# A change to a kernel

A Trainium2 kernel in raw Bass. Each change is traced through the code before it is run; then its result is given, and at the end why.

## The inputs

From the reference program:

~~~python
kernel_name = 'mk_rec_standalone_d1_rec_r8_3a41ec'
~~~

The reference program's inputs, by name, type and shape:

~~~text
r_x: float32 [512, 32, 128]
r_noise: float32 [512, 32, 8]
L0_rec_ln1_w: float32 [128]
L0_rec_ln1_b: float32 [128]
L0_rec_ln2_w: float32 [128]
L0_rec_ln2_b: float32 [128]
L0_rec_Wq: float32 [4, 128, 32]
L0_rec_Wk: float32 [4, 128, 32]
L0_rec_Wv: float32 [4, 128, 32]
L0_rec_Wo: float32 [128, 128]
L0_rec_bo: float32 [128]
L0_rec_Wr: float32 [128, 8]
L0_rec_br: float32 [8]
L0_rec_Wn: float32 [128, 8]
L0_rec_bn: float32 [8]
L0_rec_Wsk: float32 [128, 1]
L0_rec_bsk: float32 [1]
L0_rec_W1: float32 [8, 128, 512]
L0_rec_b1: float32 [8, 512]
L0_rec_W2: float32 [8, 512, 128]
L0_rec_b2: float32 [8, 128]
~~~

## The kernel

This version passes the check below. Parts that the changes do not touch are left out, as marked.

~~~python
from contextlib import ExitStack
import concourse.bass as bass
from concourse import mybir
ALU = mybir.AluOpType
ACT = mybir.ActivationFunctionType
AX = mybir.AxisListType
F32 = mybir.dt.float32
F32R = mybir.dt.float32r
BF16 = mybir.dt.bfloat16
U32 = mybir.dt.uint32
P = 128
EPS = 1e-5
NEG = -1e30
def wait(eng, sem, value):
    if not (isinstance(value, int) and value <= 0):
        eng.wait_ge(sem, value)
def build(nc, x, noise, ln1_w, ln1_b, ln2_w, ln2_b, Wq, Wk, Wv, Wo, bo, Wr, br, Wn, bn, Wsk, bsk,
          W1, b1, W2, b2, out):
    B, T, C = x.shape
    H, _, HS = Wq.shape
    E, _, HF = W1.shape
    K = 2
    N = B * T
    J = 4
    G = J * P
    NG = N // G
    NB = P // T
    CH = HF // P
    MG = K * N // G + E
    ER = N + G
    RW = 132
    LW = 96
    NL = 2 * E + 1
    FAR = 1 << 24
    BLANKS = 5
    SCALE = float(C) ** -0.5
# ... lines 37 to 40 left out
    rows = nc.dram_tensor("expert_rows", [E * ER + BLANKS * G, RW], F32, kind="Internal").ap()
    results = nc.dram_tensor("expert_results", [K * N, C], F32, kind="Internal").ap()
    results_t = results.rearrange("(n p k) c -> p n k c", k=K, p=P)
    wsplit1 = nc.dram_tensor("split_weights1", [E * P, 2 * HF + CH], F32, kind="Internal").ap()
    wsplit2 = nc.dram_tensor("split_weights2", [E * P, 2 * HF + 1], F32, kind="Internal").ap()
    ctx = ExitStack()
    with ctx:
        def sb(name, shape, dt=F32):
            return ctx.enter_context(nc.sbuf_tensor(name, shape, dt))
        def sem(name):
            return ctx.enter_context(nc.semaphore(name))
        ident = sb("ident", [P, P])
        before = sb("before", [P, P], BF16)
        ones = sb("ones", [P, P], BF16)
# ... lines 55 to 69 left out
        norm1 = sb("norm1", [C, 2])
        norm2 = sb("norm2", [C, 2])
        one = sb("one", [P, 1])
        xres = sb("xres", [P, N // P, C])
        noise_sb = sb("noise_sb", [P, N // P, E])
        gates = sb("gates", [P, N // P, K])
        keep = sb("keep", [P, N // P])
        gdiff = sb("gdiff", [P, N // P])
        gexp = sb("gexp", [P, N // P])
        gden = sb("gden", [P, N // P])
        gfirst = sb("gfirst", [P, N // P])
        gsecond = sb("gsecond", [P, N // P])
        fill = sb("fill", [P, E + 1])
        stats = sb("stats", [P, 2, J, 6])
        moments = sb("moments", [P, 2, J, 2])
        var_eps = sb("var_eps", [P, 2, J])
        log_var = sb("log_var", [P, 2, J])
        rstd0 = sb("rstd0", [P, 2, J])
        newt_a = sb("newt_a", [P, 2, J])
        newt_b = sb("newt_b", [P, 2, J])
        rstd = sb("rstd", [P, 2, J])
        shift = sb("shift", [P, 2, J])
# ... lines 92 to 109 left out
        spl = sb("spl", [P, J, E])
        nsp = sb("nsp", [P, J, E])
        noisy = sb("noisy", [P, J, E])
        top = sb("top", [P, J, 8])
        top_i = sb("top_i", [P, J, 8], U32)
        top_f = sb("top_f", [P, K, J])
        hot = sb("hot", [P, K, J, E + 1])
        hot_any = sb("hot_any", [P, J, E + 1], BF16)
        rowno = sb("rowno", [P, J, E + 1])
        rowhot = sb("rowhot", [P, K, J, E + 1])
        rows_of = sb("rows_of", [P, 2, K * J], U32)
        token = sb("token", [P, K, J])
# ... lines 122 to 139 left out
        fill_u = sb("fill_u", [P, E], U32)
        region_no = sb("region_no", [P, E])
        count = sb("count", [P, E])
# ... lines 143 to 163 left out
        ps = ctx.enter_context(nc.psum_tensor("ps", [P, 8, 512], F32))
        s_x_in0 = sem("x_in0")
        s_x_in1 = sem("x_in1")
        s_qkv_in = sem("qkv_in")
        s_consts_in = sem("consts_in")
# ... lines 169 to 178 left out
        s_noise_in = sem("noise_in")
# ... lines 180 to 194 left out
        s_norm = sem("norm")
        s_norm_log = sem("norm_log")
        s_norm_r0 = sem("norm_r0")
        s_z1 = sem("z1_made")
        s_z2 = sem("z2_made")
        s_z1T_made = sem("z1T_made")
        s_hT_made = sem("hT_made")
# ... lines 202 to 222 left out
        s_route = sem("route")
        s_noise_abs = sem("noise_abs")
        s_noise_exp = sem("noise_exp")
        s_noise_log = sem("noise_log")
        s_rank_made = sem("rank_made")
        s_token_next = sem("token_next")
        s_pay_made = sem("pay_made")
        s_word_made = sem("word_made")
        s_sent0 = sem("sent0")
        s_sent1 = sem("sent1")
        s_table = sem("table")
        s_fill_u = sem("fill_u")
        s_gate_exp = sem("gate_exp")
        s_gate = sem("gate")
        s_pads_out = sem("pads_out")
        s_zeros_set = sem("zeros_set")
        s_results_zeroed = sem("results_zeroed")
# ... lines 240 to 283 left out
        res_out = [s_res_out0, s_res_out1, s_res_out2, s_res_out3]
        f_in, f_out = [s_f_in0, s_f_in1, s_f_in2, s_f_in3], [s_f_out0, s_f_out1, s_f_out2, s_f_out3]
        Y_BANKS = (4, 7)
        NORM = 7
        ROUTE = 14
        E1 = E + 1
        BIAS = 6
        SENT = 16 * K * J
        QKV = 16 * 5
        CONSTS = 16 * 6
        TABLE = 16
        pay_u = pay[:].bitcast(U32)
        blank_u = blank[:].bitcast(U32)
        def pair(n, par, per):
            if isinstance(n, int):
                return (n // 2) * per
            return n * (per // 2) - par * (per // 2)
        def quad(n, slot, per):
            if isinstance(n, int):
                return (n // 4) * per
            return n * (per // 4) - slot * (per // 4)
        def blocks(eng, body):
            eng.wait_ge(s_table, TABLE)
            used = eng.value_load(blocks_more[0:1, 0:1], min_val=0, max_val=MG - 4) + 4
            for i in range(4):
                body(i, i)
            with eng.Fori(4, MG - 3, 4) as i:
                with eng.If(i < used):
                    for d in range(4):
                        body(i + d, d)
            return used
        def tiles(a, n):
            return a[:, bass.ds(n * J, J), :]
        def tile(a, n, j):
            return a[:, bass.ds(n * J + j, 1), :]
        def pipeline(eng, step):
            for t in range(-2, 5):
                step(t, t % 2)
            with eng.Fori(5, NG - 4, 2) as t:
                step(t, 1)
                step(t + 1, 0)
            for t in range(NG - 3, NG + 3):
                step(t, t % 2)
        def apart(eng, *waits):
            known = [(q, v if isinstance(v, int) else eng.to_reg(v)) for q, v in waits]
            if not all(isinstance(v, int) for _, v in known):
                eng.wait_ge(s_pool_consts, 1)
            for q, v in known:
                wait(eng, q, v)
        def live(n):
            return not isinstance(n, int) or 0 <= n < NG
        def splits(t):
            return (2 * (t + 2), 2 * (t + 2) + 1) if isinstance(t, int) and t < 2 else ()
        def has(i):
            return not isinstance(i, int) or i >= 0
        def upto(n):
            return min(n, NG) if isinstance(n, int) else n
# ... lines 341 to 343 left out
            def load_x(n, par):
                apart(sp, (s_z1, n - 1))
                sp.dma_start(tiles(xres, n), xt[:, bass.ds(n * J, J), :]).then_inc(x_in[par], 16)
            def zero_results(n):
                sp.dma_start(results[bass.ds(n * K * G, K * G), :].rearrange("(p r) c -> p r c", p=P),
                             zeros[:].unsqueeze(1).to_broadcast([P, K * J, C])).then_inc(s_results_zeroed, 16)
            def load_raw(e):
                slot = e % 4
                wait(sp, s_cut_low, e - 3)
                sp.dma_start(raws[slot][:, 0:HF], W1[e]).then_inc(raw_in[slot], 16)
                sp.dma_start(raws[slot][:, HF:2 * HF].rearrange("p (k c) -> p k c", c=C),
                             W2[e].rearrange("(k p) c -> p k c", p=P)).then_inc(raw_in[slot], 16)
            def store_cut(e):
                sp.wait_ge(s_cut_low, e + 1)
                for w, split in enumerate((wsplit1, wsplit2)):
                    sp.dma_start(split[e * P:(e + 1) * P, 0:2 * HF], wcut[e % 4][:, w].bitcast(F32)
                                 ).then_inc(cut_out[e % 4], 16)
# ... lines 361 to 428 left out
            def load_block(i, slot):
                row = sp.value_load(rows_at[0:1, bass.ds(i, 1)], min_val=0, max_val=E * ER + (BLANKS - 1) * G)
                at = sp.value_load(weights_at[0:1, bass.ds(i, 1)], min_val=0, max_val=(E - 1) * P)
                apart(sp, (s_x32_made, i - 3),
                          (s_words_kept, i - 3))
                sp.dma_start(xg[slot], rows[bass.ds(row, G), :].rearrange("(p j) c -> p j c", j=J)
                             ).then_inc(e_in[slot], 16)
                apart(sp, (s_yT_made, i - 3))
                sp.dma_start(w1x[:, slot].bitcast(F32), wsplit1[bass.ds(at, P), :]).then_inc(w1_in[slot], 16)
                sp.dma_start(w2x[:, slot].bitcast(F32), wsplit2[bass.ds(at, P), :]).then_inc(w2_in[slot], 16)
# ... lines 439 to 441 left out
            def load_results(n, slot):
                apart(sp, (s_f_made, n - 3))
                sp.dma_start(yin[slot], results_t[:, bass.ds(n * J, J), :, :]).then_inc(f_in[slot], 16)
# ... lines 445 to 450 left out
        def _(pe):
            def transposes(to, of, ready):
                for j in range(J):
                    m = nc.tensor.transpose(to[:, j * P:(j + 1) * P], of[:, j], ident[:])
                m.then_inc(ready, 1)
            def step(t, par):
# ... lines 457 to 503 left out
                    m.then_inc(s_o_made, 1)
                n = t - 3
                if live(n):
                    pe.wait_ge(s_route, n * ROUTE + 10)
                    wait(pe, s_route, n * ROUTE)
                    for j in range(J):
                        rank = ps[:, 7, 384 + j * E1:384 + (j + 1) * E1]
                        nc.tensor.matmul(rank, before[:], hot_any[:, j, :], start=True, stop=(j == 0))
                        for i in range(j):
                            nc.tensor.matmul(rank, ones[:], hot_any[:, i, :], start=False, stop=(i == j - 1))
                    for j in range(J):
                        m = nc.tensor.matmul(ps[:, 7, 384 + J * E1:384 + (J + 1) * E1], ones[:], hot_any[:, j, :],
                                             start=(j == 0), stop=(j == J - 1))
# ... lines 517 to 543 left out
                n = t - 2
                if live(n):
                    pe.wait_ge(s_nT_made, n + 1)
                    wait(pe, s_route, n * ROUTE - 2)
                    nc.tensor.matmul(ps[:, 7, 0:J * LW].rearrange("p (j l) -> p j l", j=J), ones[:],
                                     bias3[:, 0:LW].unsqueeze(1).to_broadcast([P, J, LW]),
                                     start=True, stop=False)
# ... lines 551 to 556 left out
            def rows_in(i, slot):
                pe.wait_ge(e_in[slot], quad(i, slot, 16) + 16)
                wait(pe, s_x32_made, i)
                transposes(ps[:, 5, :], xg[slot][:, :, 0:C], s_xgT_made)
            def rows_out(i):
                wait(pe, s_yT_made, i + 1)
                wait(pe, s_yrow_copied, i)
                transposes(ps[:, 6, :], yT[:].rearrange("c (j p) -> c j p", j=J), s_yrow_made)
            def first_layer(i, slot, c):
                par = slot % 2
                w_hi = w1x[:, slot, c * P:(c + 1) * P]
                w_lo = w1x[:, slot, HF + c * P:HF + (c + 1) * P]
                if c == 0:
                    pe.wait_ge(s_x_lo, i + 1)
                    pe.wait_ge(w1_in[slot], quad(i, slot, 16) + 16)
                wait(pe, s_h_hi, (i - 1) * CH + c + 1)
                nc.tensor.matmul(ps[:, c, :], w_hi, xhi[:, par], start=True, stop=False)
                nc.tensor.matmul(ps[:, c, :], w_hi, xlo[:, par], start=False, stop=False)
                nc.tensor.matmul(ps[:, c, :], w_lo, xhi[:, par], start=False, stop=True).then_inc(s_h_made, 1)
            def second_layer(i, slot, c):
                w_hi = w2x[:, slot, c * P:(c + 1) * P]
                w_lo = w2x[:, slot, HF + c * P:HF + (c + 1) * P]
                if c == 0:
                    pe.wait_ge(w2_in[slot], quad(i, slot, 16) + 16)
                    wait(pe, s_yT_made, i - 1)
                pe.wait_ge(s_h_lo, i * CH + c + 1)
                bank = Y_BANKS[slot % 2]
                nc.tensor.matmul(ps[:, bank, :], w_hi, hhi[:, c], start=(c == 0), stop=False)
                nc.tensor.matmul(ps[:, bank, :], w_lo, hhi[:, c], start=False, stop=False)
                nc.tensor.matmul(ps[:, bank, :], w_hi, hlo[:, c], start=False, stop=(c == CH - 1)).then_inc(s_y_part, 1)
            def experts(i, slot):
                for c in range(CH):
                    if has(i - 1):
                        second_layer(i - 1, (slot - 1) % 4, c)
                    first_layer(i, slot, c)
                    if c == 0 and has(i - 2):
                        rows_out(i - 2)
                    if c == 1:
                        rows_in(i + 1, (slot + 1) % 4)
# ... lines 596 to 606 left out
        def _(act):
            def norm_rows(z, which, n):
                for j in range(J):
                    m = nc.scalar.activation(z[:, j:j + 1], tile(xres, n, j), ACT.Identity,
                                             bias=shift[:, which, j:j + 1], scale=rstd[:, which, j:j + 1])
                return m
            def step(t, par):
                odd = 1 - par
                n = t - 3
                if live(n):
                    act.wait_ge(s_logits_made, n + 1)
                    logit = ps[:, 7, 0:J * LW].rearrange("p (j l) -> p j l", j=J)
                    nc.scalar.activation(nabs[:], logit[:, :, E:2 * E], ACT.Abs).then_inc(s_noise_abs, 1)
                    act.wait_ge(s_noise_abs, n + 1)
                    nc.scalar.activation(nexp[:], nabs[:], ACT.Exp, scale=-1.0).then_inc(s_noise_exp, 1)
                    act.wait_ge(s_noise_exp, n + 1)
                    nc.scalar.activation(nlog[:], nexp[:], ACT.Ln, bias=one[:]).then_inc(s_noise_log, 1)
                n = t + 1
                if live(n):
                    act.wait_ge(s_z1T_made, n + 1)
                    wait(act, s_v_made, n)
                    if isinstance(n, int) and n == 0:
                        act.wait_ge(s_qkv_in, QKV)
                    nc.scalar.activation(hT[:], ps[:, 4, :], ACT.Identity, bias=norm1[:, 1:2],
                                         scale=norm1[:, 0:1]).then_inc(s_hT_made, 1)
                which = slice(0 if live(t + 2) else 1, 2 if live(t - 2) else 1)
                if live(t + 2) or live(t - 2):
                    act.wait_ge(s_norm, (t + 2) * NORM + 3)
                    nc.scalar.activation(log_var[:, which], var_eps[:, which], ACT.Ln).then_inc(s_norm_log, 1)
                    act.wait_ge(s_norm_log, t + 3)
                    nc.scalar.activation(rstd0[:, which], log_var[:, which], ACT.Exp, scale=-0.5).then_inc(s_norm_r0, 1)
                n = t + 2
                if live(n):
                    act.wait_ge(s_norm, (t + 3) * NORM)
                    wait(act, s_z1T_made, n - 1)
                    norm_rows(z1[:, par], 0, n).then_inc(s_z1, 1)
# ... lines 643 to 668 left out
                if live(n):
                    act.wait_ge(s_z2T_made, n + 1)
                    wait(act, s_logits_made, n)
                    if isinstance(n, int) and n == 0:
                        act.wait_ge(s_consts_in, CONSTS)
                    nc.scalar.activation(nT[:], ps[:, 6, :], ACT.Identity, bias=norm2[:, 1:2],
                                         scale=norm2[:, 0:1]).then_inc(s_nT_made, 1)
                n = t + 1
                if live(n):
# ... lines 678 to 682 left out
                if live(n):
                    wait(act, sent[par], pair(n, par, SENT))
                    if isinstance(n, int) and n == 0:
                        act.wait_ge(s_pay_zeroed, 1)
                    nc.scalar.activation(pay[:, par, :, :, 0:C], z2[:, par].unsqueeze(1).to_broadcast([P, K, J, C]),
                                         ACT.Copy).then_inc(s_pay_made, 1)
                for e in splits(t):
                    slot = e % 4
                    act.wait_ge(raw_in[slot], 32 * (e // 4 + 1))
                    wait(act, cut_out[slot], 32 * (e // 4))
# ... lines 693 to 695 left out
            act.wait_ge(s_pool_consts, 1)
            pipeline(nc.scalar, step)
            act.wait_ge(s_route, NG * ROUTE)
            nc.scalar.activation(gexp[:], gdiff[:], ACT.Exp).then_inc(s_gate_exp, 1)
            def affine_rows(i):
                act.wait_ge(s_xgT_made, i + 1)
                wait(act, s_x_lo, i)
                nc.scalar.activation(x32[:], ps[:, 5, :], ACT.Identity, bias=norm2[:, 1:2],
                                     scale=norm2[:, 0:1]).then_inc(s_x32_made, 1)
            def experts(i, slot):
                for c in range(CH):
                    act.wait_ge(s_h_made, i * CH + c + 1)
                    wait(act, s_h_lo, i * CH + c - 1)
                    b1_c = w1x[:, slot, 2 * HF + c:2 * HF + c + 1].bitcast(F32)
                    nc.scalar.activation(h32[:, c % 2], ps[:, c, :], ACT.Relu, bias=b1_c).then_inc(s_h32_made, 1)
                    wait(act, s_y_part, (i - 1) * CH + c + 1)
                    nc.scalar.activation(hhi[:, c], ps[:, c, :], ACT.Relu, bias=b1_c).then_inc(s_h_hi, 1)
                    if c == 1:
                        affine_rows(i + 1)
            affine_rows(0)
            blocks(nc.scalar, experts)
            def store(n, slot):
                act.wait_ge(s_f_made, n + 1)
                act.dma_start(out_t[:, bass.ds(n * J, J), :], fin[slot]).then_inc(f_out[slot], 16)
# ... lines 720 to 724 left out
        @block.vector
        def _(dve):
            ev = nc.vector
            def make_masks():
                dve.wait_ge(s_pool_consts, 1)
                ev.tensor_reduce(causal[:], in_batch[:].rearrange("p b u -> p u b"), AX.X, ALU.add).then_inc(s_causal_made, 1)
                dve.wait_ge(s_causal_made, 1)
                ev.tensor_copy(mask16[:], causal[:].unsqueeze(1).to_broadcast([P, J, T])).then_inc(s_mask16, 1)
                ev.tensor_copy(ident16[:], ident[:]).then_inc(s_mask16, 1)
            def cut_biases():
                dve.wait_ge(s_biases_in, 16 * 4)
                ev.tensor_copy(bias_h[:], bias_f[:]).then_inc(s_bias_cut, 1)
                dve.wait_ge(s_bias_cut, 1)
                ev.tensor_copy(bias3[0:1], bias_h[0:1]).then_inc(s_bias_cut, 1)
                ev.tensor_tensor(bias_r[:], bias_f[:], bias_h[:], ALU.subtract).then_inc(s_bias_cut, 1)
                dve.wait_ge(s_bias_cut, 3)
                ev.tensor_copy(bias_h[:], bias_r[:]).then_inc(s_bias_cut, 1)
                dve.wait_ge(s_bias_cut, 4)
                ev.tensor_copy(bias3[32:33], bias_h[32:33]).then_inc(s_bias_cut, 1)
                ev.tensor_tensor(bias3[64:65], bias_r[64:65], bias_h[64:65], ALU.subtract).then_inc(s_bias_cut, 1)
            def step(t, par):
# ... lines 746 to 754 left out
                if norms:
# ... lines 756 to 766 left out
                    for w, n in norms:
                        for j in range(J):
                            m = ev.bn_aggr(moments[:, w, j], stats[:, w, j])
                    m.then_inc(s_norm, 1)
                if norms:
                    dve.wait_ge(s_norm, base + 2)
                    ev.tensor_scalar(var_eps[:, which], moments[:, which, :, 1], EPS, None, ALU.add).then_inc(s_norm, 1)
                if isinstance(t, int) and t == -2:
                    make_masks()
                if isinstance(t, int) and t == -1:
                    cut_biases()
                n = t - 3
                if live(n):
                    logit = ps[:, 7, 0:J * LW].rearrange("p (j l) -> p j l", j=J)
                    dve.wait_ge(s_noise_log, n + 1)
                    ev.tensor_scalar(keep[:, bass.ds(n * J, J)], logit[:, :, 2 * E], 0.0, None,
                                     ALU.is_le).then_inc(s_route, 1)
                    if isinstance(n, int) and n == 0:
                        dve.wait_ge(s_noise_in, 16)
                    ev.scalar_tensor_tensor(spl[:], logit[:, :, E:2 * E], 0.0, nlog[:], ALU.max,
                                            ALU.add).then_inc(s_route, 1)
                    dve.wait_ge(s_route, n * ROUTE + 2)
                    ev.tensor_tensor(nsp[:], spl[:], tiles(noise_sb, n), ALU.mult).then_inc(s_route, 1)
                    dve.wait_ge(s_route, n * ROUTE + 3)
                    ev.tensor_tensor(noisy[:], nsp[:], logit[:, :, 0:E], ALU.add).then_inc(s_route, 1)
                if norms:
                    dve.wait_ge(s_norm_r0, t + 3)
                    ev.tensor_tensor(newt_a[:, which], rstd0[:, which], rstd0[:, which], ALU.mult).then_inc(s_norm, 1)
                    dve.wait_ge(s_norm, base + 4)
                    ev.scalar_tensor_tensor(newt_b[:, which], newt_a[:, which], -0.5, var_eps[:, which], ALU.mult,
                                            ALU.mult).then_inc(s_norm, 1)
                    dve.wait_ge(s_norm, base + 5)
                    ev.scalar_tensor_tensor(rstd[:, which], newt_b[:, which], 1.5, rstd0[:, which], ALU.add,
                                            ALU.mult).then_inc(s_norm, 1)
                    dve.wait_ge(s_norm, base + 6)
                    ev.scalar_tensor_tensor(shift[:, which], moments[:, which, :, 0], -1.0, rstd[:, which], ALU.mult,
                                            ALU.mult).then_inc(s_norm, 1)
                n = t
                if live(n):
# ... lines 806 to 810 left out
                    ev.tensor_tensor(sc_m[:], sc, smax[:].unsqueeze(3).to_broadcast([P, H, J, T]),
                                     ALU.subtract).then_inc(s_s_less, 1)
                n = t - 3
                if live(n):
                    apart(dve, (s_route, n * ROUTE + 4))
                    for j in range(J):
                        m = ev.max(top[:, j], noisy[:, j])
                    m.then_inc(s_route, 1)
                    apart(dve, (s_route, n * ROUTE + 5))
                    for j in range(J):
                        m = ev.max_index(top_i[:, j], top[:, j], noisy[:, j])
                    m.then_inc(s_route, 1)
                    ev.tensor_tensor(gdiff[:, bass.ds(n * J, J)], top[:, :, 1], top[:, :, 0],
                                     ALU.subtract).then_inc(s_route, 1)
                    dve.wait_ge(s_route, n * ROUTE + 6)
                    ev.scalar_tensor_tensor(top_f[:], top_i[:, :, 0:K].rearrange("p j k -> p k j"), 1.0,
                                            keep[:, bass.ds(n * J, J)].unsqueeze(1).to_broadcast([P, K, J]),
                                            ALU.add, ALU.mult).then_inc(s_route, 1)
                    dve.wait_ge(s_route, n * ROUTE + 8)
                    ev.tensor_tensor(hot[:].rearrange("p k j e -> p (k j) e"),
                                     top_f[:].rearrange("p k j -> p (k j)").unsqueeze(2).to_broadcast([P, K * J, E1]),
                                     expert_no[:].unsqueeze(1).to_broadcast([P, K * J, E1]),
                                     ALU.is_equal).then_inc(s_route, 1)
                    dve.wait_ge(s_route, n * ROUTE + 9)
                    wait(dve, s_rank_made, n)
                    ev.tensor_tensor(hot_any[:], hot[:, 0], hot[:, 1], ALU.add).then_inc(s_route, 1)
                n = t
                if live(n):
                    dve.wait_ge(s_exp_made, n + 1)
                    ev.tensor_reduce(psum_row[:], probs[:], AX.X, ALU.add).then_inc(s_p_sum, 1)
                n = t - 3
                if live(n):
                    dve.wait_ge(s_rank_made, n + 1)
                    ev.tensor_tensor(rowno[:], ps[:, 7, 384:384 + J * E1].rearrange("p (j e) -> p j e", e=E1),
                                     fill[:].unsqueeze(1).to_broadcast([P, J, E1]), ALU.add).then_inc(s_route, 1)
                n = t
                if live(n):
                    dve.wait_ge(s_p_sum, n + 1)
                    ev.reciprocal(prec[:], psum_row[:]).then_inc(s_p_inv, 1)
                n = t - 3
                if live(n):
                    dve.wait_ge(s_route, n * ROUTE + 11)
                    ev.tensor_tensor(fill[:], fill[:], ps[:, 7, 384 + J * E1:384 + (J + 1) * E1],
                                     ALU.add).then_inc(s_route, 1)
                    ev.tensor_tensor(rowhot[:], hot[:], rowno[:].unsqueeze(1).to_broadcast([P, K, J, E1]),
                                     ALU.mult).then_inc(s_route, 1)
                n = t
                if live(n):
                    dve.wait_ge(s_p_inv, n + 1)
                    ev.tensor_tensor(pn[:], probs[:], prec[:].unsqueeze(3).to_broadcast([P, H, J, T]),
                                     ALU.mult).then_inc(s_p_norm, 1)
                n = t - 3
                if live(n):
                    dve.wait_ge(s_route, n * ROUTE + 13)
                    wait(dve, sent[odd], pair(n, odd, SENT))
                    with nc.allow_low_precision(reason="whole numbers below 2**24 + 1"):
                        ev.tensor_reduce(rows_of[:, odd].rearrange("p (k j) -> p k j", k=K), rowhot[:], AX.X,
# ... lines 868 to 873 left out
                                 pn[:].rearrange("p h j t -> p (h j t)")).then_inc(s_pT_made, 1)
            pipeline(nc.vector, step)
            dve.wait_ge(s_route, NG * ROUTE)
            ev.tensor_copy(fill_u[:], fill[:, 1:E1]).then_inc(s_fill_u, 1)
            ev.tensor_tensor(count[:], fill[:, 1:E1], region_no[:], ALU.subtract).then_inc(s_table, 1)
            dve.wait_ge(s_table, 1)
            ev.tensor_tensor(over[:], count[:].unsqueeze(2).to_broadcast([P, E, NG]),
                             steps512[:].unsqueeze(1).to_broadcast([P, E, NG]), ALU.is_gt).then_inc(s_table, 1)
            dve.wait_ge(s_table, 2)
            ev.tensor_reduce(blocks_of[:], over[:], AX.X, ALU.add).then_inc(s_table, 1)
# ... lines 884 to 907 left out
            ev.tensor_scalar(fours_sum[:], fours_sum[:], 1.0, 4.0, ALU.max, ALU.mult).then_inc(s_table, 1)
            dve.wait_ge(s_table, 15)
            ev.tensor_scalar(blocks_more[:], fours_sum[:], -4.0, None, ALU.add).then_inc(s_table, 1)
            dve.wait_ge(s_gate_exp, 1)
            ev.tensor_scalar(gden[:], gexp[:], 1.0, None, ALU.add).then_inc(s_gate, 1)
            dve.wait_ge(s_gate, 1)
            ev.reciprocal(gfirst[:], gden[:]).then_inc(s_gate, 1)
            dve.wait_ge(s_gate, 2)
            ev.tensor_tensor(gates[:, :, 0], gfirst[:], keep[:], ALU.mult).then_inc(s_gate, 1)
            ev.tensor_tensor(gsecond[:], gexp[:], gfirst[:], ALU.mult).then_inc(s_gate, 1)
            dve.wait_ge(s_gate, 4)
            ev.tensor_tensor(gates[:, :, 1], gsecond[:], keep[:], ALU.mult).then_inc(s_gate, 1)
            dve.wait_ge(s_gate, 5)
            def split_rows(i, par):
                dve.wait_ge(s_x32_made, i + 1)
                wait(dve, s_h_made, (i - 1) * CH)
                ev.tensor_copy(xhi[:, par], x32[:]).then_inc(s_x_hi, 1)
                dve.wait_ge(s_x_hi, i + 1)
                ev.tensor_tensor(xlo[:, par], x32[:], xhi[:, par].bitcast(F32), ALU.subtract).then_inc(s_x_lo, 1)
            def copy_yT(i, slot):
                dve.wait_ge(s_y_part, (i + 1) * CH)
                wait(dve, s_yrow_made, i)
                ev.tensor_scalar(yT[:], ps[:, Y_BANKS[slot % 2], :], w2x[:, slot, 2 * HF:2 * HF + 1].bitcast(F32), None,
                                 ALU.add).then_inc(s_yT_made, 1)
            def copy_rows(i, slot):
                dve.wait_ge(s_yrow_made, i + 1)
                wait(dve, res_out[slot], quad(i, slot, 16 * J))
                ev.tensor_copy(yrow[slot].rearrange("p j c -> p (j c)"), ps[:, 6, :]).then_inc(s_yrow_copied, 1)
            def keep_words(i, slot):
                dve.wait_ge(e_in[slot], quad(i, slot, 16) + 16)
                wait(dve, res_out[slot], quad(i, slot, 16 * J))
                ev.tensor_copy(words[:, slot], xg[slot][:, :, C].bitcast(U32)).then_inc(s_words_kept, 1)
# ... lines 940 to 977 left out
        def _(pool):
# ... lines 979 to 985 left out
            g.memset(below[:], 1.0).then_inc(s_mask_set, 1)
            g.memset(ones[:], 1.0)
            g.memset(one[:], 1.0)
            g.memset(zeros[:], 0.0).then_inc(s_zeros_set, 1)
            g.iota(expert_no[:], [[1, E1]], base=0, channel_multiplier=0, allow_small_or_imprecise_dtypes=True)
            g.iota(fill[:, 1:E1], [[ER, E]], base=0, channel_multiplier=0, allow_small_or_imprecise_dtypes=True)
            g.memset(fill[:, 0:1], float(FAR))
            g.iota(region_no[:], [[ER, E]], base=0, channel_multiplier=0, allow_small_or_imprecise_dtypes=True)
            g.iota(steps512[:], [[G, NG]], base=0, channel_multiplier=0, allow_small_or_imprecise_dtypes=True)
            g.iota(fours[:], [[4, MG // 4]], base=0, channel_multiplier=0, allow_small_or_imprecise_dtypes=True)
# ... lines 996 to 1039 left out
            def scatter(i, slot):
                apart(pool, (s_yrow_copied, i + 1))
                for j in range(J):
                    g.indirect_dma_start(results, bass.IndirectOffsetOnAxis(
                        ap=words[:, slot, j:j + 1], axis=0),
                        yrow[slot][:, j, :], None, bounds_check=K * N - 1,
                        oob_is_err=False).then_inc(res_out[slot], 16)
            def experts(i, slot):
                if has(i - 2):
                    scatter(i - 2, (slot - 2) % 4)
# ... lines 1050 to 1053 left out
_INS = ['r_x', 'r_noise', 'L0_rec_ln1_w', 'L0_rec_ln1_b', 'L0_rec_ln2_w', 'L0_rec_ln2_b', 'L0_rec_Wq', 'L0_rec_Wk',
        'L0_rec_Wv', 'L0_rec_Wo', 'L0_rec_bo', 'L0_rec_Wr', 'L0_rec_br', 'L0_rec_Wn', 'L0_rec_bn', 'L0_rec_Wsk',
        'L0_rec_bsk', 'L0_rec_W1', 'L0_rec_b1', 'L0_rec_W2', 'L0_rec_b2']
def kernel(**inputs):
# ... lines 1058 to 1063 left out
    for name in _INS:
        a = _np.ascontiguousarray(inputs[name])
        arrays[f"in_{name}"] = a
        args.append(nc.dram_tensor(f"in_{name}", a.shape, _mybir.dt.from_np(a.dtype), kind="ExternalInput").ap())
    out = nc.dram_tensor("out_0", inputs['r_x'].shape, _mybir.dt.float32, kind="ExternalOutput").ap()
# ... lines 1069 to 1072 left out
~~~

## The check

Each version is built for the chip and then run in the instruction-level simulator with its race detector on. The run must end, and the outputs must be finite and agree with the reference within bounds. A version can fail by a data race, a semaphore race, a deadlock, NaN or inf, wrong values, a read of memory that it has not written, or a refusal by the build. The simulator fills memory that was never written with NaN and refuses most reads of bytes that still belong to an earlier tile.

## Change 1, to the kernel above

~~~diff
--- before.py
+++ after.py
@@ -73,19 +73,16 @@
         xres = sb("xres", [P, N // P, C])
         noise_sb = sb("noise_sb", [P, N // P, E])
         gates = sb("gates", [P, N // P, K])
-        keep = sb("keep", [P, N // P])
         gdiff = sb("gdiff", [P, N // P])
         gexp = sb("gexp", [P, N // P])
         gden = sb("gden", [P, N // P])
-        gfirst = sb("gfirst", [P, N // P])
-        gsecond = sb("gsecond", [P, N // P])
         fill = sb("fill", [P, E + 1])
         stats = sb("stats", [P, 2, J, 6])
         moments = sb("moments", [P, 2, J, 2])
-        var_eps = sb("var_eps", [P, 2, J])
+        eps = sb("eps", [P, 1])
         log_var = sb("log_var", [P, 2, J])
         rstd0 = sb("rstd0", [P, 2, J])
-        newt_a = sb("newt_a", [P, 2, J])
+        half_sq = sb("half_sq", [P, 2, J])
         newt_b = sb("newt_b", [P, 2, J])
         rstd = sb("rstd", [P, 2, J])
         shift = sb("shift", [P, 2, J])
@@ -111,11 +108,13 @@
         nsp = sb("nsp", [P, J, E])
         noisy = sb("noisy", [P, J, E])
         top = sb("top", [P, J, 8])
+        top2 = sb("top2", [P, N // P, K])
+        skip_sign = sb("skip_sign", [P, J])
+        ones_row = sb("ones_row", [1, P])
         top_i = sb("top_i", [P, J, 8], U32)
         top_f = sb("top_f", [P, K, J])
         hot = sb("hot", [P, K, J, E + 1])
         hot_any = sb("hot_any", [P, J, E + 1], BF16)
-        rowno = sb("rowno", [P, J, E + 1])
         rowhot = sb("rowhot", [P, K, J, E + 1])
         rows_of = sb("rows_of", [P, 2, K * J], U32)
         token = sb("token", [P, K, J])
@@ -195,6 +194,8 @@
         s_norm = sem("norm")
         s_norm_log = sem("norm_log")
         s_norm_r0 = sem("norm_r0")
+        s_norm_sq = sem("norm_sq")
+        s_norm_signs = sem("norm_signs")
         s_z1 = sem("z1_made")
         s_z2 = sem("z2_made")
         s_z1T_made = sem("z1T_made")
@@ -224,6 +225,8 @@
         s_noise_abs = sem("noise_abs")
         s_noise_exp = sem("noise_exp")
         s_noise_log = sem("noise_log")
+        s_skip_sign = sem("skip_sign")
+        s_top_kept = sem("top_kept")
         s_rank_made = sem("rank_made")
         s_token_next = sem("token_next")
         s_pay_made = sem("pay_made")
@@ -233,6 +236,7 @@
         s_table = sem("table")
         s_fill_u = sem("fill_u")
         s_gate_exp = sem("gate_exp")
+        s_gate_diff = sem("gate_diff")
         s_gate = sem("gate")
         s_pads_out = sem("pads_out")
         s_zeros_set = sem("zeros_set")
@@ -284,8 +288,9 @@
         res_out = [s_res_out0, s_res_out1, s_res_out2, s_res_out3]
         f_in, f_out = [s_f_in0, s_f_in1, s_f_in2, s_f_in3], [s_f_out0, s_f_out1, s_f_out2, s_f_out3]
         Y_BANKS = (4, 7)
-        NORM = 7
-        ROUTE = 14
+        NORM = 5
+        SQRT_HALF = 0.5 ** 0.5
+        ROUTE = 11
         E1 = E + 1
         BIAS = 6
         SENT = 16 * K * J
@@ -504,11 +509,13 @@
                     m.then_inc(s_o_made, 1)
                 n = t - 3
                 if live(n):
-                    pe.wait_ge(s_route, n * ROUTE + 10)
+                    pe.wait_ge(s_route, n * ROUTE + 8)
                     wait(pe, s_route, n * ROUTE)
+                    nc.tensor.matmul(ps[:, 7, 384:384 + J * E1].rearrange("p (j e) -> p j e", e=E1), ones_row[:],
+                                     fill[0:1].unsqueeze(1).to_broadcast([1, J, E1]), start=True, stop=False)
                     for j in range(J):
                         rank = ps[:, 7, 384 + j * E1:384 + (j + 1) * E1]
-                        nc.tensor.matmul(rank, before[:], hot_any[:, j, :], start=True, stop=(j == 0))
+                        nc.tensor.matmul(rank, before[:], hot_any[:, j, :], start=False, stop=(j == 0))
                         for i in range(j):
                             nc.tensor.matmul(rank, ones[:], hot_any[:, i, :], start=False, stop=(i == j - 1))
                     for j in range(J):
@@ -544,7 +551,7 @@
                 n = t - 2
                 if live(n):
                     pe.wait_ge(s_nT_made, n + 1)
-                    wait(pe, s_route, n * ROUTE - 2)
+                    wait(pe, s_route, n * ROUTE - 1)
                     nc.tensor.matmul(ps[:, 7, 0:J * LW].rearrange("p (j l) -> p j l", j=J), ones[:],
                                      bias3[:, 0:LW].unsqueeze(1).to_broadcast([P, J, LW]),
                                      start=True, stop=False)
@@ -621,20 +628,26 @@
                     nc.scalar.activation(nexp[:], nabs[:], ACT.Exp, scale=-1.0).then_inc(s_noise_exp, 1)
                     act.wait_ge(s_noise_exp, n + 1)
                     nc.scalar.activation(nlog[:], nexp[:], ACT.Ln, bias=one[:]).then_inc(s_noise_log, 1)
+                    wait(act, s_route, (n - 1) * ROUTE + 6)
+                    nc.scalar.activation(skip_sign[:], logit[:, :, 2 * E], ACT.Sign).then_inc(s_skip_sign, 1)
                 n = t + 1
                 if live(n):
                     act.wait_ge(s_z1T_made, n + 1)
                     wait(act, s_v_made, n)
                     if isinstance(n, int) and n == 0:
-                        act.wait_ge(s_qkv_in, QKV)
+                        act.wait_ge(s_norm_signs, 1)
                     nc.scalar.activation(hT[:], ps[:, 4, :], ACT.Identity, bias=norm1[:, 1:2],
                                          scale=norm1[:, 0:1]).then_inc(s_hT_made, 1)
                 which = slice(0 if live(t + 2) else 1, 2 if live(t - 2) else 1)
                 if live(t + 2) or live(t - 2):
-                    act.wait_ge(s_norm, (t + 2) * NORM + 3)
-                    nc.scalar.activation(log_var[:, which], var_eps[:, which], ACT.Ln).then_inc(s_norm_log, 1)
+                    act.wait_ge(s_norm, (t + 2) * NORM + 2)
+                    nc.scalar.activation(log_var[:, which], moments[:, which, :, 1], ACT.Ln,
+                                         bias=eps[:]).then_inc(s_norm_log, 1)
                     act.wait_ge(s_norm_log, t + 3)
                     nc.scalar.activation(rstd0[:, which], log_var[:, which], ACT.Exp, scale=-0.5).then_inc(s_norm_r0, 1)
+                    act.wait_ge(s_norm_r0, t + 3)
+                    nc.scalar.activation(half_sq[:, which], rstd0[:, which], ACT.Square,
+                                         scale=SQRT_HALF).then_inc(s_norm_sq, 1)
                 n = t + 2
                 if live(n):
                     act.wait_ge(s_norm, (t + 3) * NORM)
@@ -670,7 +683,7 @@
                     act.wait_ge(s_z2T_made, n + 1)
                     wait(act, s_logits_made, n)
                     if isinstance(n, int) and n == 0:
-                        act.wait_ge(s_consts_in, CONSTS)
+                        act.wait_ge(s_norm_signs, 2)
                     nc.scalar.activation(nT[:], ps[:, 6, :], ACT.Identity, bias=norm2[:, 1:2],
                                          scale=norm2[:, 0:1]).then_inc(s_nT_made, 1)
                 n = t + 1
@@ -686,6 +699,10 @@
                         act.wait_ge(s_pay_zeroed, 1)
                     nc.scalar.activation(pay[:, par, :, :, 0:C], z2[:, par].unsqueeze(1).to_broadcast([P, K, J, C]),
                                          ACT.Copy).then_inc(s_pay_made, 1)
+                n = t - 3
+                if live(n):
+                    act.wait_ge(s_route, n * ROUTE + 4)
+                    nc.scalar.activation(tiles(top2, n), top[:, :, 0:K], ACT.Copy).then_inc(s_top_kept, 1)
                 for e in splits(t):
                     slot = e % 4
                     act.wait_ge(raw_in[slot], 32 * (e // 4 + 1))
@@ -696,6 +713,7 @@
             act.wait_ge(s_pool_consts, 1)
             pipeline(nc.scalar, step)
             act.wait_ge(s_route, NG * ROUTE)
+            act.wait_ge(s_gate_diff, 1)
             nc.scalar.activation(gexp[:], gdiff[:], ACT.Exp).then_inc(s_gate_exp, 1)
             def affine_rows(i):
                 act.wait_ge(s_xgT_made, i + 1)
@@ -725,6 +743,9 @@
         @block.vector
         def _(dve):
             ev = nc.vector
+            def turn_scale(norm, loaded, value):
+                dve.wait_ge(loaded, value)
+                ev.tensor_scalar(norm[:, 0:1], norm[:, 0:1], -1.0, None, ALU.mult).then_inc(s_norm_signs, 1)
             def make_masks():
                 dve.wait_ge(s_pool_consts, 1)
                 ev.tensor_reduce(causal[:], in_batch[:].rearrange("p b u -> p u b"), AX.X, ALU.add).then_inc(s_causal_made, 1)
@@ -768,37 +789,32 @@
                         for j in range(J):
                             m = ev.bn_aggr(moments[:, w, j], stats[:, w, j])
                     m.then_inc(s_norm, 1)
-                if norms:
-                    dve.wait_ge(s_norm, base + 2)
-                    ev.tensor_scalar(var_eps[:, which], moments[:, which, :, 1], EPS, None, ALU.add).then_inc(s_norm, 1)
                 if isinstance(t, int) and t == -2:
+                    turn_scale(norm1, s_qkv_in, QKV)
                     make_masks()
                 if isinstance(t, int) and t == -1:
+                    turn_scale(norm2, s_consts_in, CONSTS)
                     cut_biases()
                 n = t - 3
                 if live(n):
                     logit = ps[:, 7, 0:J * LW].rearrange("p (j l) -> p j l", j=J)
                     dve.wait_ge(s_noise_log, n + 1)
-                    ev.tensor_scalar(keep[:, bass.ds(n * J, J)], logit[:, :, 2 * E], 0.0, None,
-                                     ALU.is_le).then_inc(s_route, 1)
                     if isinstance(n, int) and n == 0:
                         dve.wait_ge(s_noise_in, 16)
                     ev.scalar_tensor_tensor(spl[:], logit[:, :, E:2 * E], 0.0, nlog[:], ALU.max,
                                             ALU.add).then_inc(s_route, 1)
+                    dve.wait_ge(s_route, n * ROUTE + 1)
+                    ev.tensor_tensor(nsp[:], spl[:], tiles(noise_sb, n), ALU.mult).then_inc(s_route, 1)
                     dve.wait_ge(s_route, n * ROUTE + 2)
-                    ev.tensor_tensor(nsp[:], spl[:], tiles(noise_sb, n), ALU.mult).then_inc(s_route, 1)
-                    dve.wait_ge(s_route, n * ROUTE + 3)
                     ev.tensor_tensor(noisy[:], nsp[:], logit[:, :, 0:E], ALU.add).then_inc(s_route, 1)
                 if norms:
-                    dve.wait_ge(s_norm_r0, t + 3)
-                    ev.tensor_tensor(newt_a[:, which], rstd0[:, which], rstd0[:, which], ALU.mult).then_inc(s_norm, 1)
+                    dve.wait_ge(s_norm_sq, t + 3)
+                    ev.scalar_tensor_tensor(newt_b[:, which], moments[:, which, :, 1], EPS, half_sq[:, which], ALU.add,
+                                            ALU.mult).then_inc(s_norm, 1)
+                    dve.wait_ge(s_norm, base + 3)
+                    ev.scalar_tensor_tensor(rstd[:, which], newt_b[:, which], -1.5, rstd0[:, which], ALU.add,
+                                            ALU.mult).then_inc(s_norm, 1)
                     dve.wait_ge(s_norm, base + 4)
-                    ev.scalar_tensor_tensor(newt_b[:, which], newt_a[:, which], -0.5, var_eps[:, which], ALU.mult,
-                                            ALU.mult).then_inc(s_norm, 1)
-                    dve.wait_ge(s_norm, base + 5)
-                    ev.scalar_tensor_tensor(rstd[:, which], newt_b[:, which], 1.5, rstd0[:, which], ALU.add,
-                                            ALU.mult).then_inc(s_norm, 1)
-                    dve.wait_ge(s_norm, base + 6)
                     ev.scalar_tensor_tensor(shift[:, which], moments[:, which, :, 0], -1.0, rstd[:, which], ALU.mult,
                                             ALU.mult).then_inc(s_norm, 1)
                 n = t
@@ -812,47 +828,43 @@
                                      ALU.subtract).then_inc(s_s_less, 1)
                 n = t - 3
                 if live(n):
-                    apart(dve, (s_route, n * ROUTE + 4))
+                    apart(dve, (s_route, n * ROUTE + 3),
+                               (s_top_kept, n))
                     for j in range(J):
                         m = ev.max(top[:, j], noisy[:, j])
                     m.then_inc(s_route, 1)
-                    apart(dve, (s_route, n * ROUTE + 5))
+                    apart(dve, (s_route, n * ROUTE + 4))
                     for j in range(J):
                         m = ev.max_index(top_i[:, j], top[:, j], noisy[:, j])
                     m.then_inc(s_route, 1)
-                    ev.tensor_tensor(gdiff[:, bass.ds(n * J, J)], top[:, :, 1], top[:, :, 0],
-                                     ALU.subtract).then_inc(s_route, 1)
+                    apart(dve, (s_route, n * ROUTE + 5),
+                               (s_skip_sign, n + 1))
+                    ev.scalar_tensor_tensor(top_f[:], skip_sign[:].unsqueeze(1).to_broadcast([P, K, J]), float(E),
+                                            top_i[:, :, 0:K].rearrange("p j k -> p k j"),
+                                            ALU.mult, ALU.max).then_inc(s_route, 1)
                     dve.wait_ge(s_route, n * ROUTE + 6)
-                    ev.scalar_tensor_tensor(top_f[:], top_i[:, :, 0:K].rearrange("p j k -> p k j"), 1.0,
-                                            keep[:, bass.ds(n * J, J)].unsqueeze(1).to_broadcast([P, K, J]),
-                                            ALU.add, ALU.mult).then_inc(s_route, 1)
-                    dve.wait_ge(s_route, n * ROUTE + 8)
                     ev.tensor_tensor(hot[:].rearrange("p k j e -> p (k j) e"),
                                      top_f[:].rearrange("p k j -> p (k j)").unsqueeze(2).to_broadcast([P, K * J, E1]),
                                      expert_no[:].unsqueeze(1).to_broadcast([P, K * J, E1]),
                                      ALU.is_equal).then_inc(s_route, 1)
-                    dve.wait_ge(s_route, n * ROUTE + 9)
+                    dve.wait_ge(s_route, n * ROUTE + 7)
                     wait(dve, s_rank_made, n)
                     ev.tensor_tensor(hot_any[:], hot[:, 0], hot[:, 1], ALU.add).then_inc(s_route, 1)
                 n = t
                 if live(n):
                     dve.wait_ge(s_exp_made, n + 1)
                     ev.tensor_reduce(psum_row[:], probs[:], AX.X, ALU.add).then_inc(s_p_sum, 1)
-                n = t - 3
-                if live(n):
-                    dve.wait_ge(s_rank_made, n + 1)
-                    ev.tensor_tensor(rowno[:], ps[:, 7, 384:384 + J * E1].rearrange("p (j e) -> p j e", e=E1),
-                                     fill[:].unsqueeze(1).to_broadcast([P, J, E1]), ALU.add).then_inc(s_route, 1)
                 n = t
                 if live(n):
                     dve.wait_ge(s_p_sum, n + 1)
                     ev.reciprocal(prec[:], psum_row[:]).then_inc(s_p_inv, 1)
                 n = t - 3
                 if live(n):
-                    dve.wait_ge(s_route, n * ROUTE + 11)
+                    dve.wait_ge(s_rank_made, n + 1)
                     ev.tensor_tensor(fill[:], fill[:], ps[:, 7, 384 + J * E1:384 + (J + 1) * E1],
                                      ALU.add).then_inc(s_route, 1)
-                    ev.tensor_tensor(rowhot[:], hot[:], rowno[:].unsqueeze(1).to_broadcast([P, K, J, E1]),
+                    ev.tensor_tensor(rowhot[:], hot[:], ps[:, 7, 384:384 + J * E1].rearrange(
+                        "p (j e) -> p j e", e=E1).unsqueeze(1).to_broadcast([P, K, J, E1]),
                                      ALU.mult).then_inc(s_route, 1)
                 n = t
                 if live(n):
@@ -861,7 +873,7 @@
                                      ALU.mult).then_inc(s_p_norm, 1)
                 n = t - 3
                 if live(n):
-                    dve.wait_ge(s_route, n * ROUTE + 13)
+                    dve.wait_ge(s_route, n * ROUTE + 10)
                     wait(dve, sent[odd], pair(n, odd, SENT))
                     with nc.allow_low_precision(reason="whole numbers below 2**24 + 1"):
                         ev.tensor_reduce(rows_of[:, odd].rearrange("p (k j) -> p k j", k=K), rowhot[:], AX.X,
@@ -874,8 +886,8 @@
                                  pn[:].rearrange("p h j t -> p (h j t)")).then_inc(s_pT_made, 1)
             pipeline(nc.vector, step)
             dve.wait_ge(s_route, NG * ROUTE)
-            ev.tensor_copy(fill_u[:], fill[:, 1:E1]).then_inc(s_fill_u, 1)
-            ev.tensor_tensor(count[:], fill[:, 1:E1], region_no[:], ALU.subtract).then_inc(s_table, 1)
+            ev.tensor_copy(fill_u[:], fill[:, 0:E]).then_inc(s_fill_u, 1)
+            ev.tensor_tensor(count[:], fill[:, 0:E], region_no[:], ALU.subtract).then_inc(s_table, 1)
             dve.wait_ge(s_table, 1)
             ev.tensor_tensor(over[:], count[:].unsqueeze(2).to_broadcast([P, E, NG]),
                              steps512[:].unsqueeze(1).to_broadcast([P, E, NG]), ALU.is_gt).then_inc(s_table, 1)
@@ -908,16 +920,15 @@
             ev.tensor_scalar(fours_sum[:], fours_sum[:], 1.0, 4.0, ALU.max, ALU.mult).then_inc(s_table, 1)
             dve.wait_ge(s_table, 15)
             ev.tensor_scalar(blocks_more[:], fours_sum[:], -4.0, None, ALU.add).then_inc(s_table, 1)
+            dve.wait_ge(s_top_kept, NG)
+            ev.tensor_tensor(gdiff[:], top2[:, :, 1], top2[:, :, 0], ALU.subtract).then_inc(s_gate_diff, 1)
             dve.wait_ge(s_gate_exp, 1)
             ev.tensor_scalar(gden[:], gexp[:], 1.0, None, ALU.add).then_inc(s_gate, 1)
             dve.wait_ge(s_gate, 1)
-            ev.reciprocal(gfirst[:], gden[:]).then_inc(s_gate, 1)
+            ev.reciprocal(gates[:, :, 0], gden[:]).then_inc(s_gate, 1)
             dve.wait_ge(s_gate, 2)
-            ev.tensor_tensor(gates[:, :, 0], gfirst[:], keep[:], ALU.mult).then_inc(s_gate, 1)
-            ev.tensor_tensor(gsecond[:], gexp[:], gfirst[:], ALU.mult).then_inc(s_gate, 1)
-            dve.wait_ge(s_gate, 4)
-            ev.tensor_tensor(gates[:, :, 1], gsecond[:], keep[:], ALU.mult).then_inc(s_gate, 1)
-            dve.wait_ge(s_gate, 5)
+            ev.tensor_tensor(gates[:, :, 1], gexp[:], gates[:, :, 0], ALU.mult).then_inc(s_gate, 1)
+            dve.wait_ge(s_gate, 3)
             def split_rows(i, par):
                 dve.wait_ge(s_x32_made, i + 1)
                 wait(dve, s_h_made, (i - 1) * CH)
@@ -986,10 +997,12 @@
             g.memset(below[:], 1.0).then_inc(s_mask_set, 1)
             g.memset(ones[:], 1.0)
             g.memset(one[:], 1.0)
+            g.memset(eps[:], EPS)
             g.memset(zeros[:], 0.0).then_inc(s_zeros_set, 1)
             g.iota(expert_no[:], [[1, E1]], base=0, channel_multiplier=0, allow_small_or_imprecise_dtypes=True)
-            g.iota(fill[:, 1:E1], [[ER, E]], base=0, channel_multiplier=0, allow_small_or_imprecise_dtypes=True)
-            g.memset(fill[:, 0:1], float(FAR))
+            g.iota(fill[:, 0:E], [[ER, E]], base=0, channel_multiplier=0, allow_small_or_imprecise_dtypes=True)
+            g.memset(fill[:, E:E1], float(FAR))
+            g.memset(ones_row[:], 1.0)
             g.iota(region_no[:], [[ER, E]], base=0, channel_multiplier=0, allow_small_or_imprecise_dtypes=True)
             g.iota(steps512[:], [[G, NG]], base=0, channel_multiplier=0, allow_small_or_imprecise_dtypes=True)
             g.iota(fours[:], [[4, MG // 4]], base=0, channel_multiplier=0, allow_small_or_imprecise_dtypes=True)
~~~

### Trace

1. Hunks in order.
- SBUF: drops `keep`, `gfirst`, `gsecond`, `var_eps`, `newt_a`, `rowno`; adds `eps`, `half_sq`, `top2`, `skip_sign`, `ones_row` [1, P].
- New semaphores: `norm_sq`, `norm_signs`, `skip_sign`, `top_kept`, `gate_diff`. NORM 7→5, ROUTE 14→11.
- PE rank stage: waits +8; a seed matmul `ones_row` × `fill[0:1]` into bank 7 with start=True; the `before` matmuls become start=False. Logits stage waits `n*ROUTE - 1`.
- ACT: Sign of logit column 2E; `hT`/`nT` wait on `s_norm_signs`; Ln with `bias=eps`; Square into `half_sq`; copy of `top` into `top2`; wait on `s_gate_diff`.
- DVE: `turn_scale` negates the norm scales; Newton step rewritten; routing renumbered; `rowhot` reads PSUM directly; `fill` columns 0:E; gates without `keep`.
- Pool: memsets of `eps`, `ones_row`; `fill` with FAR in column E.

2. `s_route` per group: spl +1, nsp +2, noisy +3, max +4, max_index +5, top_f +6, hot +7, hot_any +8, fill +9, rowhot +10, rows_of +11. Total 11 matches ROUTE. The increment of `rows_of` is on a left-out line; the old count of 14 needs it to be one. PE rank waits +8 (hot_any). Logits of n wait 11n−1 = (n−1)·11+10, the rowhot of n−1, the last DVE read of bank 7; n=1 gives 10, the last group 11·NG−12. Waits in left-out lines that use ROUTE or NORM offsets are not visible.

3. `s_norm` per step: stats +1 (left out), aggr +2, newt_b +3, rstd +4, shift +5; NORM=5. ACT Ln waits +2, after `bn_aggr`. Is `moments` overwritten while Ln reads it? The next step's `bn_aggr` follows DVE's `wait_ge(s_norm_sq, t + 3)`, which follows Ln by way of `s_norm_log` and `s_norm_r0`. `half_sq` of step t+1 follows Ln waiting (t+3)·5+2, beyond newt_b at (t+2)·5+3. At t=−2: Ln waits 2, `s_norm_sq` waits 1, DVE waits 3 and 4. Ordered.

4. Arithmetic. half_sq = r²/2; newt_b = (v+eps)r²/2; rstd = (newt_b−1.5)·r, the negative of the old value; shift = −mean·rstd is also negated. So z1 and z2 are negated, and `turn_scale` negates `norm1[:, 0:1]`, `norm2[:, 0:1]`. Visible consumers: `hT` (norm1), `nT` (norm2), and `pay`→`x32` through `scale=norm2[:, 0:1]`. Each gets (−z)(−w)+b. `hT` at n=0 waits `s_norm_signs` 1, `nT` waits 2. Both increments come from DVE, whose queue is strict FIFO by the Trainium skill, "PSUM — Partial Sum Buffer", so 1 means norm1. Uses of z in left-out lines are not visible.

5. `skip_sign` against its SBUF neighbours. ACT waits (n−1)·11+6, the previous `top_f` read; DVE waits `s_skip_sign` n+1 before `top_f`. Both directions are closed. top_f = max(sign·E, index): E for a positive logit, hitting the FAR column E; the index otherwise, including logit 0 as `is_le` did. The gates lose `keep`; skipped tokens then depend on zeroed `results` rows, and combine is left out.

6. `top2`. ACT waits +4 and reads `top`; DVE `max` of n waits `s_top_kept` n. Is there a cycle? The copy of n−1 is late in ACT step t−1 and needs DVE max of n−1 in step t−1, which needs the copy from step t−2. No cycle among printed lines. `gdiff` waits `s_top_kept` NG; `gexp` waits `s_gate_diff`; the `s_gate` counts 1, 2, 3 match.

7. Rank matmuls and written-bits. The same PSUM page says `first_mm` clears bits over the whole bank and any matmul write sets them on its columns. The seed writes 384:384+4·E1 on 128 partitions and sets those bits; rank j=0..3 add onto it; the totals group then clears the bank bits with start=True, after the ranks, and data stays. Operand dtypes: the seed is fp32×fp32 while the rest of the group is bf16; the Trainium skill does not say whether the builder accepts that mix. The values multiply 1.0 by whole numbers; FAR = 2^24 plus a rank may round but stays out of range. `fill` read by PE: for n>0 `wait(pe, s_route, n*ROUTE)` covers fill +9 of n−1, and the DVE update waits `s_rank_made` n+1. For n=0, `fill` and `ones_row` come from Pool; ACT waits `s_pool_consts` before its pipeline, and PE is behind ACT through `s_noise_log` → `s_route`, provided the left-out increment follows these memsets.

8. Sign's read of PSUM bank 7. It is issued after `.then_inc(s_noise_log, 1)`. DVE does `dve.wait_ge(s_noise_log, n + 1)` and then reads `logit[:, :, E:2 * E]` in `spl`, later `logit[:, :, 0:E]` in `noisy`, both in bank 7 on all 128 partitions. Before the change the only ACT read of bank 7 was Abs, which precedes `s_noise_log` through `s_noise_abs` and `s_noise_exp`, so ACT had left the bank before DVE entered. Is Sign ordered against `spl`? At n=0 (t=3): ACT's wait is (−1)·11+6 = −5 and is dropped, so Sign starts right after Ln, just as DVE is released for `spl`. At n=1 the wait is 6, met in the previous step. At a middle or last group it is likewise already met. DVE's first wait on `s_skip_sign` comes only before `top_f`, at +5, after `spl` (+1) and `noisy` (+3). No semaphore separates Sign from those two reads. The PSUM page states that two different engines on one bank × quadrant collide, read against read included, even on disjoint columns. This is an unordered ACT-read/DVE-read pair on bank 7, in every group, first at n=0.

9. Sign against PE writes of bank 7. The rank matmuls wait +8, after `top_f`, which waited on Sign. The next logits wait +10. Ordered. `rowhot` has one PSUM input and one SBUF input, which is legal; it follows `s_rank_made` on the DVE queue, and `hot` is rewritten only after rows_of waited +10.

10. ACT tail: `gexp` waits NG·11 and `s_gate_diff`; DVE reaches `gdiff` after the table, needing only `s_top_kept` = NG from ACT's pipeline. No deadlock.

11. Weighing. Counts, signs and SBUF orderings close. The fp32 seed matmul carries an unknown build risk that the printed lines do not settle. The bank-7 pair of step 8 is unordered on every schedule from group 0 onward, before any output is compared. The forecast is a data race, a PSUM bank conflict between the Sign activation and DVE's `spl`/`noisy` reads; a pass would need the detector to ignore read-read bank overlap.

Verdict before the run: it fails with a data race (chance of passing: 24 in 100).

### Result

The version failed with a data race.

~~~text
PsumBankConflict: PSUM bank conflict (core 0): DVE READ(ps) and the earlier Activation READ(ps) both use PSUM bank 7, partitions 0-31, and nothing orders them: the earlier instruction is Activation instruction #74 and engine DVE is only synchronized with Activation instructions through #73.
Prior Instruction I-3363 : ACT Activation out=[dt.float32@skip_sign_set:[[4, 128], [1, 4]]] in=[dt.float32@ps_set+3600:[[4096, 128], [96, 4]], 0, 1, 0] func=ActivationFunctionType.Sign  update:S[skip_sign]++1
Current Instruction I-4450 : DVE TensorScalarPtr wait:S[noise_in]>=16 out=[dt.float32@spl_set:[[32, 128], [1, 32]]] in=[dt.float32@ps_set+3592:[[4096, 128], [96, 4], [1, 8]], 0, dt.float32@nlog_set:[[32, 128], [1, 32]]] op0=AluOpType.max reverse0=False op1=AluOpType.add reverse1=False apply_transpose=False is_tensor_scalar_addr=False is_scalar_tensor_tensor=True is_tensor_tensor_scan=False negate_second_output=False  update:S[route]++1
~~~

## Why change 1 failed

Another version passed the same check. Against the failing version:

~~~diff
--- before.py
+++ after.py
@@ -515,9 +515,10 @@
                                      fill[0:1].unsqueeze(1).to_broadcast([1, J, E1]), start=True, stop=False)
                     for j in range(J):
                         rank = ps[:, 7, 384 + j * E1:384 + (j + 1) * E1]
-                        nc.tensor.matmul(rank, before[:], hot_any[:, j, :], start=False, stop=(j == 0))
+                        nc.tensor.matmul(rank, before[:], hot_any[:, j, :], start=False, stop=False)
                         for i in range(j):
-                            nc.tensor.matmul(rank, ones[:], hot_any[:, i, :], start=False, stop=(i == j - 1))
+                            nc.tensor.matmul(rank, ones[:], hot_any[:, i, :], start=False,
+                                             stop=(i == j - 1 and j == J - 1))
                     for j in range(J):
                         m = nc.tensor.matmul(ps[:, 7, 384 + J * E1:384 + (J + 1) * E1], ones[:], hot_any[:, j, :],
                                              start=(j == 0), stop=(j == J - 1))
@@ -624,12 +625,12 @@
                     act.wait_ge(s_logits_made, n + 1)
                     logit = ps[:, 7, 0:J * LW].rearrange("p (j l) -> p j l", j=J)
                     nc.scalar.activation(nabs[:], logit[:, :, E:2 * E], ACT.Abs).then_inc(s_noise_abs, 1)
+                    wait(act, s_route, (n - 1) * ROUTE + 6)
+                    nc.scalar.activation(skip_sign[:], logit[:, :, 2 * E], ACT.Sign).then_inc(s_skip_sign, 1)
                     act.wait_ge(s_noise_abs, n + 1)
                     nc.scalar.activation(nexp[:], nabs[:], ACT.Exp, scale=-1.0).then_inc(s_noise_exp, 1)
                     act.wait_ge(s_noise_exp, n + 1)
                     nc.scalar.activation(nlog[:], nexp[:], ACT.Ln, bias=one[:]).then_inc(s_noise_log, 1)
-                    wait(act, s_route, (n - 1) * ROUTE + 6)
-                    nc.scalar.activation(skip_sign[:], logit[:, :, 2 * E], ACT.Sign).then_inc(s_skip_sign, 1)
                 n = t + 1
                 if live(n):
                     act.wait_ge(s_z1T_made, n + 1)
~~~

The added ACT line `nc.scalar.activation(skip_sign[:], logit[:, :, 2 * E], ACT.Sign)` reads PSUM bank 7 and is issued after the Ln that increments `s_noise_log`. DVE's `dve.wait_ge(s_noise_log, n + 1)` therefore covers ACT only up to the Ln, as the message says: synchronized through #73, while Sign is #74 (I-3363). DVE then runs the `spl` instruction (I-4450), reading `logit[:, :, E:2 * E]` in the same bank. It carries the `noise_in` wait, so this is n = 0, where ACT's wait value (−1)·11+6 = −5 is dropped. DVE's `s_skip_sign` wait comes only before `top_f`. In the kernel before the change, Abs, then the one printed ACT read of `logit`, finished before Ln through `s_noise_abs` and `s_noise_exp`.

The rule is stated by the message and by the Trainium skill, "PSUM — Partial Sum Buffer": two engines on one bank × quadrant collide, read against read included, even on disjoint columns. A chip would be harmed when the two reads overlap: status 1004 and wrong data read (not run).

The repair moves Sign and its wait ahead of Exp and Ln. The same page gives ScalarE's queue as strict FIFO, so `s_noise_log` now comes after Sign, and the checker counts Sign among the synchronized instructions. This orders the pair and cures the reported fault. The passing version also changes the `stop` flags of the rank matmuls, so that only the last matmul onto the seeded columns carries `stop`. The message does not concern those lines, and the runs do not show whether that edit was needed.

The trace in hindsight. Step 8 decided it, naming the Sign read against the `spl` read of bank 7, at n = 0, with the read-against-read rule. Step 7 did not examine the `stop` flags, which the passing version changes. The run settles step 7's doubt: the build accepted the fp32 seed matmul beside bf16 matmuls, and the passing version keeps it. It settles step 11's doubt too: the detector does flag two reads of one bank. Steps 2 and 3 inferred the `rows_of` and stats increments from left-out lines. Steps 4, 5, 6 and 7 left other uses of z, combine, unseen waits and the `s_pool_consts` increment open; the passing version keeps those lines and passes in the simulator.

To carry over. When a PSUM read is moved to another engine, check that it is issued before the instruction whose semaphore hands that bank to the next engine. Guarding only the SBUF output of the moved instruction leaves the bank × quadrant unordered against the other engine's accesses that come before that guard, even for two reads.
